# A change to a kernel

A Trainium2 kernel in raw Bass. Each change is traced through the code before it is run; then its result is given, and at the end why.

## The inputs

From the reference program:

~~~python
kernel_name = 'mk_lm_tower_d1_tok_ids1024_r4_3a3f6a'
~~~

The reference program's inputs, by name, type and shape:

~~~text
x: int32 [4, 512]
L0_tok_W: float32 [50257, 256]
L0_attn_Wq: float32 [256, 256]
L0_attn_bq: float32 [256]
L0_attn_Wk: float32 [256, 256]
L0_attn_bk: float32 [256]
L0_attn_Wv: float32 [256, 256]
L0_attn_bv: float32 [256]
L0_attn_Wo: float32 [256, 256]
L0_attn_bo: float32 [256]
L0_ffn_W_qkv: float32 [256, 768]
L0_ffn_b_qkv: float32 [768]
L0_ffn_W_gate: float32 [256, 8]
L0_ffn_b_gate: float32 [8]
L0_ffn_W_experts: float32 [8, 256, 256]
L0_ffn_b_experts: float32 [8, 256]
~~~

## The kernel

This version passes the check below. Parts that the changes do not touch are left out, as marked.

~~~python
from contextlib import ExitStack
import numpy as np
import concourse.bass as bass
from concourse import mybir
F32 = mybir.dt.float32
BF16 = mybir.dt.bfloat16
I32 = mybir.dt.int32
U32 = mybir.dt.uint32
ALU = mybir.AluOpType
ACT = mybir.ActivationFunctionType
AX = mybir.AxisListType
P = 128
B = 4
T = 512
NT = T // P
D = 256
NC = D // P
H = 16
HD = D // H
G = 4
GH = H // G
E = 8
TOP_K = 2
PARTS = 3
K_OF_Q = (3, 2, 1)
NB = sum(K_OF_Q)
SHIFT_ROW = NB * HD
KROWS = SHIFT_ROW + 2
VW = 32
# ... lines 30 to 36 left out
LOCAL, FULL = 0, 1
# ... lines 38 to 43 left out
START_ROWS, START_SHIFT = 27, 32
STAGES = ((LOCAL, 0), (LOCAL, 1), (LOCAL, 2), (FULL, 0), (LOCAL, 3), (FULL, 1), (FULL, 2), (FULL, 3))
LAST = len(STAGES) - 1
STAGE = {kb: s for s, kb in enumerate(STAGES)}
START = -1
PREPS = {
    START: (("local", 0, 0), ("local", 1, 15)),
    0: (("local", 2, 1),),
# ... lines 52 to 61 stand in the diff
X_STEP = (6, 7)
Q_STEPS = {"first": (9, 10, 11, 12), "later": (9, 11, 13, 15)}
# ... lines 64 to 81 stand in the diff
    return [sum(per_stage[STAGES[i][0]] for i in range(s)) for s in range(len(STAGES) + 1)]
# ... lines 83 to 85 left out
V_BEFORE = summed_before([len(V_STEPS[kind]) for kind in (LOCAL, FULL)])
# ... lines 87 to 96 left out
def rows_beside(s, u):
    kind = STAGES[s][0]
# ... lines 99 to 101 left out
    if s == LAST:
        return []
# ... lines 104 to 109 stand in the diff
def first_rows(t):
# ... lines 111 to 126 left out
    kind = STAGES[s][0]
# ... lines 128 to 136 left out
def prep_jobs(what, b, step):
    jobs = []
    if what in ("local", "full"):
# ... lines 140 to 150 left out
    if what == "route" and step == 0:
        jobs.append(("route", b, 0))
# ... lines 153 to 158 stand in the diff
        s, t = s - 1, HALF_SLOTS + t
        if s == START:
            return []
    jobs = [("shift", 0, 0)] if s == START and t == START_SHIFT else []
# ... lines 163 to 167 left out
    for what, b, first in PREPS[s]:
# ... lines 169 to 171 left out
    jobs = []
# ... lines 173 to 175 left out
JOBS = all_jobs()
JOB = {job: n for n, job in enumerate(JOBS)}
def tower(nc, x, tok_w, wq, bq, wk, bk, wv, bv, wo, bo, wqkv, bqkv, wg, bg, wexp, bexp, out):
    with ExitStack() as ctx:
        def sb(name, shape, dt=F32):
            return ctx.enter_context(nc.sbuf_tensor(name, shape, dt))
        def sem(name):
            return ctx.enter_context(nc.semaphore(name))
        ids = sb("ids", [P, B * NT], I32)
        h = sb("h", [P, B * NT, D])
# ... lines 186 to 192 stand in the diff
        w_v = sb("w_v", [P, NC, D])
        w_o = sb("w_o", [P, NC, D])
        w_qkv = sb("w_qkv", [P, NC, 3 * D + E])
        w_exp = [w_q, w_k, w_v] + [sb(f"w_exp{k}", [P, NC, D]) for k in range(W_RING - 3)]
        xs = [sb(f"xs{k}", [P, 2, D]) for k in range(X_RING)]
        xsT = [sb(f"xsT{k}", [P, 2 * NC * P]) for k in (0, 1)]
        ys = [sb(f"ys{k}", [P, 2, D]) for k in range(Y_RING)]
# ... lines 200 to 205 left out
        rest = sb("rest", [P, 2, T])
        QS = [sb(f"QS{k}", [P, H, T], BF16) for k in (0, 1)]
        KS = [sb(f"KS{k}", [P, H, T], BF16) for k in (0, 1)]
        VS = [sb(f"VS{k}", [P, NT, VCOLS]) for k in range(3)]
        prob = sb("prob", [P, 2, GH, T])
        prob_local = prob[:, :, :, :].rearrange("p s i (a w) -> p s a i w", a=2)
# ... lines 212 to 219 stand in the diff
        rden = sb("rden", [P, NT, GH])
# ... lines 221 to 240 left out
        before = sb("before", [P, E, E])
        rank = sb("rank", [P, NT, E])
        chosen = sb("chosen", [P, NT, E])
        comb = [sb(f"comb{k}", [P, NT, E]) for k in (0, 1)]
# ... lines 245 to 251 stand in the diff
        row_int = sb("row_int", [P, 1], I32)
        tile_no = sb("tile_no", [P, EXPERT_TILES])
        tile_slot = sb("tile_slot", [P, EXPERT_TILES])
        row_no = sb("row_no", [P, 1])
        over = sb("over", [P, E, BLOCKS])
        blocks = sb("blocks", [P, E])
        earlier = sb("earlier", [P, E, E])
# ... lines 259 to 265 stand in the diff
        tile_row = sb("tile_row", [P, EXPERT_TILES])
        w_rows = sb("w_rows", [P, EXPERT_TILES], I32)
        SC = [ctx.enter_context(nc.psum_tensor(f"SC{i}", [P, T], F32)) for i in (0, 1)]
        ST = [ctx.enter_context(nc.psum_tensor(f"ST{i}", [P, T], F32)) for i in range(3)]
# ... lines 270 to 276 stand in the diff
        s_w = sem("qkv_weights_loaded")
# ... lines 278 to 289 left out
        s_qk_ps = sem("qk_in_psum")
        s_part1 = sem("part1")
        s_rest = sem("rest")
        s_part2 = sem("part2")
        s_part3 = sem("part3")
        s_v_ps = sem("v_in_psum")
# ... lines 296 to 318 left out
        s_gs = sem("gate_steps")
        s_gexp = sem("gate_exp")
        s_comb = sem("comb")
# ... lines 322 to 324 left out
        s_yb = sem("biases_added")
        s_iota = sem("numbers_set")
        s_no = sem("numbers_as_floats")
        s_filled = sem("sorted_rows_zeroed")
        s_sel = sem("experts_selected")
        s_route_ps = sem("counts_in_psum")
        s_route = sem("route_steps")
        s_sorted = [sem(f"rows_sorted{b}") for b in range(B)]
        s_xs = [sem(f"sorted_rows_loaded{k}") for k in range(X_RING)]
        s_xs_ps = sem("sorted_rows_turned")
        s_xsT = sem("xsT")
        s_w_exp = [sem(f"expert_weights{k}") for k in range(W_RING)]
        s_ex_ps = sem("experts_in_psum")
        s_ys = sem("ys")
# ... lines 339 to 344 stand in the diff
        STACK_PIECES = 2 * PARTS
        STACK_LOADS = 16 * STACK_PIECES
        STACK_SLOT = 2
        block = ctx.enter_context(nc.Block())
# ... lines 349 to 360 stand in the diff
        def _(sp):
            sp.dma_start(ids[:, :], x).then_inc(s_ids, 16)
            for dst, src in ((w_q, wq), (w_k, wk), (w_v, wv)):
                sp.dma_start(dst[:, :, :], src.rearrange("(c p) n -> p c n", p=P)).then_inc(s_w, 16)
            for j, src in enumerate((bq, bk)):
                for c in range(NC):
                    sp.dma_start(qk_bias[LOCAL][:, j, c:c + 1], src[c * P:(c + 1) * P].unsqueeze(1)).then_inc(s_w, 16)
# ... lines 368 to 398 left out
            def shift_rows(group):
                s, g = group // G, group % G
                sp.wait_ge(s_shT, group + 1)
                for j in range(2):
                    sp.dma_start(QS[s % 2][SHIFT_ROW + j:SHIFT_ROW + j + 1, g * GH:(g + 1) * GH, :],
                                 shiftT[j * GH:(j + 1) * GH, :]).then_inc(s_shrow, 16)
# ... lines 405 to 411 stand in the diff
                    p = STAGE[(LOCAL, FULL)[what == "full"], b]
# ... lines 413 to 415 left out
                        write_parts(p, 1)
# ... lines 417 to 442 stand in the diff
                for what, b, first in PREPS[START]:
                    prep(what, b, t - first)
# ... lines 445 to 448 left out
            for s in range(len(STAGES)):
                kind, b = STAGES[s]
                for u in range(UNITS):
# ... lines 452 to 460 left out
                    if s == 3 and u == 0:
                        sp.wait_ge(s_iota, 3)
# ... lines 463 to 475 stand in the diff
            pool.memset(minus_half[:, :], -0.5).then_inc(s_zero, 1)
# ... lines 477 to 480 left out
            pool.memset(before[:, :, :], 1.0).then_inc(s_zero, 1)
# ... lines 482 to 497 left out
            def expert_constants():
                pool.iota(tile_int[:, :], [[1, EXPERT_TILES]], base=0, channel_multiplier=0).then_inc(s_iota, 1)
                pool.iota(row_int[:, :], [[0, 1]], base=0, channel_multiplier=1).then_inc(s_iota, 1)
                pool.memset(ys[0][:, 0, :], 0.0).then_inc(s_iota, 1)
                pool.memset(ones_bf[:, :], 1.0).then_inc(s_no, 1)
                pool.wait_ge(s_iota, 3)
                pool.tensor_copy(tile_no[:, :], tile_int[:, :]).then_inc(s_no, 1)
                pool.tensor_copy(row_no[:, :], row_int[:, :]).then_inc(s_no, 1)
                pool.wait_ge(s_no, 3)
# ... lines 507 to 552 stand in the diff
                pool.tensor_tensor(var_eps[:, :], var[:, :], eps[:, :], ALU.add).then_inc(s_eps, 1)
# ... lines 554 to 564 left out
            def mask(s, u):
                pool.wait_ge(s_prob, SCORES_BEFORE[s] + BANKS[LOCAL] * (u + 1))
                own = prob_local[:, u % 2, u // 2 % 2, :, 0:P]
                pool.affine_select(out=own, in_=own, compare_op=ALU.is_ge, fill=0.0, base=0,
                                   pattern=[[0, GH], [1, P]], channel_multiplier=-1).then_inc(s_masked, 1)
# ... lines 570 to 577 stand in the diff
            def prep(what, b, step):
                if what in ("local", "full"):
# ... lines 580 to 585 left out
                    if what == "local" and step == q_step(p)[3] + 4:
# ... lines 587 to 602 stand in the diff
                if t == 8:
# ... lines 604 to 629 left out
        def _(act):
# ... lines 631 to 637 left out
            def second_part(p, i):
                act.wait_ge(s_rest, at(p, 4, i + 1))
                act.copy(parts[:, i, 1, :], rest[:, i % 2, :]).then_inc(s_part2, 1)
# ... lines 641 to 649 stand in the diff
                    act.wait_ge(s_qk_ps, at(p, 4, 0))
                act.copy(xT_of(p)[:, c, :], bank_of(("x", p, c))[:, :]).then_inc(s_xT, 1)
            def copy_AO(b, c):
                act.wait_ge(s_ao_ps, at(b, NC, c + 1))
                if b in (0, 2):
                    act.wait_ge(s_qk_ps, at(STAGE[LOCAL, b // 2 + 2], 4, 4))
# ... lines 656 to 667 stand in the diff
                    act.wait_ge(s_shrow, 32 * group)
                turned = bank_of(("shift", group, 0))[:, :].bitcast(BF16)
                act.copy(shiftT[:, :], turned[0:2 * GH, 0:T]).then_inc(s_shT, 1)
# ... lines 671 to 693 left out
            def prep(what, b, step):
                if what in ("local", "full"):
                    p = STAGE[(LOCAL, FULL)[what == "full"], b]
                    for c in range(NC):
# ... lines 698 to 704 stand in the diff
                            second_part(p, i)
# ... lines 706 to 708 left out
                    if what == "full" and step == COMB_STEP:
# ... lines 710 to 712 left out
                        act.copy(combT[:, :], bank_of(("comb", b, 0))[0:E, :]).then_inc(s_combT, 1)
# ... lines 714 to 716 left out
                            copy_AO(b, c)
# ... lines 718 to 724 stand in the diff
            for t in range(START_SLOTS):
# ... lines 726 to 751 left out
        def _(dve):
# ... lines 753 to 759 left out
            def mean_var(p):
# ... lines 761 to 770 left out
                dve.scalar_tensor_tensor(out=var[:, :], in0=var[:, :], scalar=1.0 / D, in1=apart[:, :],
                                         op0=ALU.mult, op1=ALU.add).then_inc(s_mv, 1)
            def norm_apply(p, t):
                kind, b = STAGES[p]
                if t == 0:
# ... lines 776 to 783 stand in the diff
# ... lines 784 to 854 left out
            def add_projected(b, j):
                dve.wait_ge(s_hb, at(b, NT, NT))
                dve.wait_ge(s_wo_ps, at(b, 2, j + 1))
                rows = h[:, b * NT + 2 * j:b * NT + 2 * j + 2, :]
                dve.tensor_tensor(rows, bank_of(("wo", b, j))[:, :].rearrange("p (t n) -> p t n", t=2), rows,
# ... lines 860 to 868 stand in the diff
            def gate_weights(b, quarter):
# ... lines 870 to 885 left out
                if quarter == 3:
                    gate_step(b, dve.scalar_tensor_tensor(out=chosen[:, :, :], in0=rank[:, :, :],
                                                          scalar=TOP_K - 0.5, in1=gexp[:, :, :], op0=ALU.is_lt,
# ... lines 889 to 899 stand in the diff
                                                       ALU.is_equal), 13 + k)
# ... lines 901 to 961 stand in the diff
                for k in range(TOP_K):
# ... lines 963 to 969 stand in the diff
                    p = STAGE[(LOCAL, FULL)[what == "full"], b]
# ... lines 971 to 986 left out
                if what == "out":
                    for j in range(2):
                        if step == WO_STEP[j]:
# ... lines 990 to 1001 stand in the diff
                    if name == "q":
                        leave_rest(of, i)
                    if name == "o":
                        normalise(of)
# ... lines 1006 to 1014 stand in the diff
                    prep(what, b, t - first)
# ... lines 1016 to 1037 left out
        def _(pe):
            def claim(job):
                n = JOB[job]
                if n >= 2:
                    name, of, i = JOBS[n - 2]
                    if name == "shift":
                        pe.wait_ge(s_shT, of + 1)
                    if name == "o":
                        pe.wait_ge(s_norm, of + 1)
                    if name == "x":
                        pe.wait_ge(s_xT, at(of, NC, i + 1))
                    if name == "q":
                        pe.wait_ge(s_rest, at(of, 4, i + 1))
# ... lines 1051 to 1057 stand in the diff
                        pe.wait_ge(s_h2, at(of, 2, i + 1))
                    if name == "comb":
                        pe.wait_ge(s_combT, of + 1)
# ... lines 1061 to 1071 stand in the diff
                    pe.matmul(OB[:, 0:D], ident[:, :], w_q[:, 0, :], start=True, stop=True)
            def turn_x(p, c):
                bank = claim(("x", p, c))
                for t in range(NT):
                    pe.wait_ge(s_xn, at(p, NT, t + 1))
                    mm = pe.transpose(bank[:, t * P:(t + 1) * P], xn_of(p)[:, t, c * P:(c + 1) * P], ident[:, :])
# ... lines 1078 to 1123 left out
            def project_out(b, j, between):
                bank = claim(("wo", b, j))
                pe.wait_ge(s_ao, at(b, NC, NC))
                for t in (2 * j, 2 * j + 1):
                    if t == 2 * j + 1:
                        between()
                    for c in range(NC):
# ... lines 1131 to 1141 stand in the diff
                for t in range(PAIR_TILES):
                    mm = pe.matmul(cols[:, t + 1:, :], ones_bf[:, :],
# ... lines 1144 to 1172 stand in the diff
                pe.wait_ge(s_sh, group + 1)
                for t in range(NT):
                    mm = pe.transpose(turned[0:2 * GH, t * P:(t + 1) * P], shift[:, t, :], ident_bf[:, :])
                mm.then_inc(s_shT_ps, 1)
# ... lines 1177 to 1182 left out
            def half_slot(s, t, rows):
                rows = list(rows)
                def between():
                    while rows:
                        row_scores(*rows.pop(0))
                for n, (name, of, i) in enumerate(half_slot_jobs(s, t)):
# ... lines 1189 to 1204 left out
                    if name == "comb":
                        turn_comb(of)
# ... lines 1207 to 1217 stand in the diff
                n = TILES[kind]
# ... lines 1219 to 1326 left out
~~~

## The check

Each version is built for the chip and then run in the instruction-level simulator with its race detector on. The run must end, and the outputs must be finite and agree with the reference within bounds. A version can fail by a data race, a semaphore race, a deadlock, NaN or inf, wrong values, a read of memory that it has not written, or a refusal by the build. The simulator fills memory that was never written with NaN and refuses most reads of bytes that still belong to an earlier tile.

## Change 1, to the kernel above

~~~diff
--- before.py
+++ after.py
@@ -52,10 +52,10 @@
     1: (("out", 0, 0), ("full", 0, 9)),
     2: (("full", 0, -23), ("out", 1, 0), ("local", 3, 9)),
     3: (("out", 2, 0), ("full", 1, 9)),
-    4: (("full", 1, -23), ("route", 0, 1), ("full", 2, 1), ("experts", 0, 33)),
-    5: (("experts", 0, 1), ("out", 3, 0), ("full", 3, 9), ("combine", 0, 30)),
-    6: (("full", 3, -23), ("combine", 0, -2), ("route", 1, 1), ("experts", 1, 19), ("combine", 1, 21)),
-    7: (("experts", 1, -13), ("combine", 1, -11), ("combine", 2, 16), ("combine", 3, 20)),
+    4: (("full", 1, -23), ("full", 2, 1), ("route", 0, 28), ("dense", 2, 32)),
+    5: (("route", 0, -4), ("dense", 2, 0), ("out", 3, 0), ("full", 3, 9), ("experts", 0, 36)),
+    6: (("full", 3, -23), ("experts", 0, 4), ("dense", 3, 33)),
+    7: (("experts", 0, -28), ("dense", 3, 1), ("combine", 0, 2), ("combine", 1, 10)),
 }
 START_SLOTS = 36
 HALF_SLOTS = 2 * UNITS
@@ -64,18 +64,20 @@
 V_STEPS = {"first": (13, 14), LOCAL: (10, 12), FULL: (8, 8, 9, 10)}
 GATE_STEP, COMB_STEP, EB_STEP = 10, 22, (25, 27)
 AO_STEP, WO_STEP = (2, 6), (8, 9)
-GATE_STEPS = 16
-READ_LATER = ("q", "ex", "o", "eb", "route")
-PAIR_TILES = 2 * NT
+GATE_STEPS, DENSE_GATE_STEPS = 16, 12
+READ_LATER = ("q", "ex", "dx", "o", "eb", "route")
+SPARSE = 2
+PAIR_TILES = SPARSE * NT
 EXPERT_TILES = 2 * PAIR_TILES + E
 TILE_JOBS = EXPERT_TILES // 2
 BLOCKS = 2 * NT * 2
 ROUTE_STEPS = 13
 SCATTER_STEP = 4
-SCATTERS = (1, 2)
-GATHERS = (1, 1, 2, 2)
-W_RING, X_RING, Y_RING = 6, 3, 3
-LOAD_STEP, W_STEP, STORE_STEP, ADD_STEP = -4, -3, 6, 5
+DENSE_JOBS = 2 * E
+W_RING, X_RING, Y_RING = 5, 3, 2
+LOAD_STEP, W_STEP, DENSE_W_STEP, STORE_STEP, ADD_STEP = -4, -3, -8, 6, 6
+EX_BEFORE = {2: 0, 0: DENSE_JOBS, 3: DENSE_JOBS + TILE_JOBS}
+W_BEFORE = {2: 0, 0: E, 3: E + EXPERT_TILES}
 def at(b, per_batch, k):
     return b * per_batch + k
 def summed_before(per_stage):
@@ -104,6 +106,14 @@
     after = STAGES[s + 1][0]
     first, end = (-(-TILES[after] * LEAD[after] * (head - H + j) // LEAD[kind]) for j in (0, 1))
     return [(s + 1, k) for k in range(first, end)]
+def gate_step_no(b, k):
+    return GATE_STEPS * min(b, SPARSE) + DENSE_GATE_STEPS * max(b - SPARSE, 0) + k
+def last_bank(n):
+    if n < W_BEFORE[0]:
+        return 2 * n + 1
+    if n < W_BEFORE[3]:
+        return EX_BEFORE[0] + (n - W_BEFORE[0]) // 2
+    return EX_BEFORE[3] + 2 * (n - W_BEFORE[3]) + 1
 def begun(s, t):
     per = BANKS[STAGES[s][0]]
     return SCORES_BEFORE[s] + per * (t // 2) + per // 2 * (t % 2) + 1
@@ -153,6 +163,8 @@
     if what == "experts":
         jobs += [(name, b, i) for name, first in (("xs", 0), ("ex", 2)) for i in range(TILE_JOBS)
                  if step == first + 2 * i]
+    if what == "dense":
+        jobs += [("dx", b, i) for i in range(DENSE_JOBS) if step == 2 * i]
     return jobs
 def half_slot_jobs(s, t):
     if s > START and t < 0:
@@ -186,7 +198,7 @@
         xn_local = sb("xn_local", [P, NT, D])
         xn_full = [sb(f"xn_full{k}", [P, NT, D]) for k in (0, 1)]
         xT_local = sb("xT_local", [P, NC, T])
-        xT_full = sb("xT_full", [P, NC, T])
+        xT_full = [sb(f"xT_full{k}", [P, NC, T]) for k in (0, 1)]
         AOT = xT_local
         w_q = sb("w_q", [P, NC, D])
         w_k = sb("w_k", [P, NC, D])
@@ -212,8 +224,8 @@
         OT = sb("OT", [P, T])
         AO = sb("AO", [P, NT, D])
         AF = AO
-        y = [buffer[:, k, :].rearrange("p (k d) -> p k d", k=TOP_K) for buffer in (xT_local, xT_full, rest)
-             for k in (0, 1)]
+        y = [buffer[:, k, :].rearrange("p (k d) -> p k d", k=TOP_K) for buffer in (xT_local, rest)
+             for k in (0, 1)] + xs
         neg_max = [sb(f"neg_max{k}", [P, NT, H]) for k in (0, 1)]
         shift = sb("shift", [P, NT, 2 * GH], BF16)
         shiftT = sb("shiftT", [2 * GH, T], BF16)
@@ -245,7 +257,7 @@
         sel = sb("sel", [P, PAIR_TILES, E], BF16)
         pick = sb("pick", [P, PAIR_TILES, TOP_K, E])
         picked = sb("picked", [P, PAIR_TILES, TOP_K, E])
-        weight = [sb(f"weight{k}", [P, PAIR_TILES, TOP_K]) for k in (0, 1)]
+        weight = sb("weight", [P, PAIR_TILES, TOP_K])
         tri = sb("tri", [P, P], BF16)
         ones_bf = sb("ones_bf", [P, P], BF16)
         tile_int = sb("tile_int", [P, EXPERT_TILES], I32)
@@ -259,7 +271,7 @@
         base = sb("base", [P, E])
         position = sb("position", [P, PAIR_TILES, E])
         slot_f = sb("slot_f", [P, PAIR_TILES, TOP_K])
-        slots = [sb(f"slots{k}", [P, PAIR_TILES, TOP_K], I32) for k in (0, 1)]
+        slots = sb("slots", [P, PAIR_TILES, TOP_K], I32)
         ends = sb("ends", [P, E])
         ended = sb("ended", [P, EXPERT_TILES, E])
         tile_expert = sb("tile_expert", [P, EXPERT_TILES])
@@ -270,7 +282,7 @@
         OB = ctx.enter_context(nc.psum_tensor("OB", [P, T], F32))
         R = [ctx.enter_context(nc.psum_tensor(f"R{i}", [P, T], F32)) for i in (0, 1)]
         x_sorted = nc.dram_tensor("x_sorted", [EXPERT_TILES * P, D], F32).ap()
-        y_sorted = [nc.dram_tensor(f"y_sorted{k}", [EXPERT_TILES * P, D], F32).ap() for k in (0, 1)]
+        y_sorted = nc.dram_tensor("y_sorted", [EXPERT_TILES * P, D], F32).ap()
         scratch = [nc.dram_tensor(f"scratch{s}", [4, HD, PARTS, 8, T], BF16).ap() for s in range(len(STAGES))]
         s_ids = sem("ids_loaded")
         s_rows = [sem(f"rows_gathered{b}") for b in range(B)]
@@ -339,6 +351,8 @@
         s_stored = [sem(f"ys_stored{k}") for k in range(Y_RING)]
         s_y = [sem(f"outputs_gathered{k}") for k in range(len(y))]
         s_moe = sem("expert_output_added")
+        s_dense = sem("dense_output_added")
+        s_w_dense = [sem(f"dense_weights{k}") for k in range(W_RING)]
         s_yadd = sem("attention_added")
         s_out = sem("output_written")
         QK_LOADS, OTHER_LOADS = 9, 10
@@ -349,12 +363,13 @@
         def bank_of(job):
             return R[JOB[job] % 2]
         def xT_of(p):
-            return xT_local if STAGES[p][0] == LOCAL else xT_full
+            kind, b = STAGES[p]
+            return xT_local if kind == LOCAL else xT_full[b % 2]
         def xn_of(p):
             kind, b = STAGES[p]
-            return xn_local if kind == LOCAL or b == 2 else xn_full[b % 3]
-        def routed(q, k):
-            return at(q, ROUTE_STEPS, k)
+            return xn_local if kind == LOCAL or b >= SPARSE else xn_full[b]
+        def dense_no(b, e):
+            return at(b - SPARSE, E, e)
         def ring_count(n, ring):
             return 16 * (n // ring + 1)
         @block.sync
@@ -405,7 +420,10 @@
             out_v = out.rearrange("b (w p) d -> b p w d", p=P)
             def write_out(b):
                 sp.wait_ge(s_yadd, at(b, G, G))
-                sp.wait_ge(s_moe, at(b, 2 * NT, 2 * NT))
+                if b < SPARSE:
+                    sp.wait_ge(s_moe, at(b, 2 * NT, 2 * NT))
+                else:
+                    sp.wait_ge(s_dense, at(b - SPARSE, NT * E, NT * E))
                 sp.dma_start(out_v[b], h[:, b * NT:(b + 1) * NT, :]).then_inc(s_out, 16)
             def prep(what, b, step):
                 if what in ("local", "full"):
@@ -417,26 +435,37 @@
                 if what == "experts":
                     for i in range(TILE_JOBS):
                         if step == LOAD_STEP + 2 * i:
-                            load_sorted(b, i)
+                            load_sorted(i)
                         if step == STORE_STEP + 2 * i:
-                            store_outputs(b, i)
+                            store_outputs(i)
+                if what == "dense":
+                    for e in range(E):
+                        if step == DENSE_W_STEP + 4 * e:
+                            load_weights(b, e)
             def zero_sorted(j):
                 sp.dma_start(x_sorted[j * P:(j + 1) * P, :], ys[0][:, 0, :]).then_inc(s_filled, 16)
-            def load_sorted(q, i):
-                n = at(q, TILE_JOBS, i)
+            def load_sorted(i):
                 if i == 0:
-                    for b in (2 * q, 2 * q + 1):
+                    for b in range(SPARSE):
                         sp.wait_ge(s_sorted[b], 16 * NT * TOP_K)
-                if n >= X_RING:
-                    sp.wait_ge(s_xs_ps, n - X_RING + 1)
-                sp.dma_start(xs[n % X_RING][:, :, :],
+                if i >= X_RING:
+                    sp.wait_ge(s_xs_ps, i - X_RING + 1)
+                sp.dma_start(xs[i % X_RING][:, :, :],
                              x_sorted[2 * i * P:2 * (i + 1) * P, :].rearrange("(j p) d -> p j d", p=P))\
-                    .then_inc(s_xs[n % X_RING], 16)
-            def store_outputs(q, i):
-                n = at(q, TILE_JOBS, i)
-                sp.wait_ge(s_ys, n + 1)
-                sp.dma_start(y_sorted[q][2 * i * P:2 * (i + 1) * P, :].rearrange("(j p) d -> p j d", p=P),
-                             ys[n % Y_RING][:, :, :]).then_inc(s_stored[n % Y_RING], 16)
+                    .then_inc(s_xs[i % X_RING], 16)
+            def store_outputs(i):
+                sp.wait_ge(s_ys, i + 1)
+                sp.dma_start(y_sorted[2 * i * P:2 * (i + 1) * P, :].rearrange("(j p) d -> p j d", p=P),
+                             ys[i % Y_RING][:, :, :]).then_inc(s_stored[i % Y_RING], 16)
+            def load_weights(b, e):
+                n = W_BEFORE[b] + e
+                if n == 0:
+                    sp.wait_ge(s_qk_ps, at(STAGE[LOCAL, B - 1], 4, 4))
+                    sp.wait_ge(s_v_ps, V_BEFORE[STAGE[LOCAL, B - 1] + 1])
+                if n >= W_RING:
+                    sp.wait_ge(s_ex_ps, last_bank(n - W_RING) + 1)
+                sp.dma_start(w_exp[n % W_RING][:, :, :], wexp[e].rearrange("(c p) n -> p c n", p=P))\
+                    .then_inc(s_w_dense[dense_no(b, e) % W_RING], 16)
             for t in range(START_SLOTS):
                 if t == START_SHIFT:
                     shift_rows(0)
@@ -463,13 +492,14 @@
                     if s == 3 and u < EXPERT_TILES // 2:
                         zero_sorted(2 * u)
                         zero_sorted(2 * u + 1)
-                    if (s, u) in ((6, 14), (7, 1), (7, 14)):
-                        write_out((s - 6) + (u == 14 and s == LAST))
+                    for b, slot in ((2, 3), (0, 8), (1, 12)):
+                        if (s, u) == (LAST, slot):
+                            write_out(b)
             write_out(B - 1)
             for m in range(2):
                 sp.wait_ge(s_written[m], 32 * PARTS * len(STAGES))
             for k in range(Y_RING):
-                sp.wait_ge(s_stored[k], ring_count(2 * TILE_JOBS - Y_RING + k, Y_RING))
+                sp.wait_ge(s_stored[k], ring_count(TILE_JOBS - Y_RING + k, Y_RING))
             sp.wait_ge(s_out, 16 * B)
         @block.gpsimd
         def _(pool):
@@ -507,46 +537,37 @@
                 pool.tensor_scalar(tile_slot[:, :], tile_no[:, :], float(P), None, ALU.mult).then_inc(s_no, 1)
                 pool.affine_select(out=tri[:, :], in_=ones_bf[:, :], compare_op=ALU.is_gt, fill=0.0, base=0,
                                    pattern=[[1, P]], channel_multiplier=-1).then_inc(s_no, 1)
-            def sort_rows(q, n):
-                b, t, k = 2 * q + n // (NT * TOP_K), n // TOP_K % NT, n % TOP_K
+            def sort_rows(n):
+                b, t, k = n // (NT * TOP_K), n // TOP_K % NT, n % TOP_K
                 if n == 0:
                     pool.wait_ge(s_filled, 16 * EXPERT_TILES)
-                    pool.wait_ge(s_route, routed(q, 8))
-                    if q > 0:
-                        pool.wait_ge(s_xs_ps, q * TILE_JOBS)
+                    pool.wait_ge(s_route, 8)
                 pool.indirect_dma_start(
-                    x_sorted, bass.IndirectOffsetOnAxis(ap=slots[q][:, b % 2 * NT + t, k:k + 1].bitcast(U32), axis=0),
+                    x_sorted, bass.IndirectOffsetOnAxis(ap=slots[:, b * NT + t, k:k + 1].bitcast(U32), axis=0),
                     xn_of(STAGE[FULL, b])[:, t, :], None).then_inc(s_sorted[b], 16)
-            def gather_weights(q, j):
-                n = at(q, EXPERT_TILES, j)
+            def gather_weights(j):
+                n = W_BEFORE[0] + j
                 if j == 0:
-                    pool.wait_ge(s_route, routed(q, 13))
-                if n == 0:
-                    pool.wait_ge(s_qk_ps, at(STAGE[LOCAL, B - 1], 4, 4))
-                    pool.wait_ge(s_v_ps, V_BEFORE[STAGE[LOCAL, B - 1] + 1])
-                if n >= W_RING:
-                    pool.wait_ge(s_ex_ps, (n - W_RING) // 2 + 1)
+                    pool.wait_ge(s_route, 13)
+                pool.wait_ge(s_ex_ps, last_bank(n - W_RING) + 1)
                 pool.indirect_dma_start(
                     w_exp[n % W_RING][:, :, :].rearrange("p c n -> p (c n)"), None,
                     wexp.rearrange("e (p c) n -> (e p) (c n)", c=NC),
                     bass.IndirectOffsetOnAxis(ap=w_rows[:, j:j + 1].bitcast(U32), axis=0),
-                ).then_inc(s_w_exp[n % W_RING], 16)
-            def gather_output(b, t, k):
-                q, n = b // 2, b * NT + t
+                ).then_inc(s_w_exp[j % W_RING], 16)
+            def gather_output(n, k):
                 if n == 0 and k == 0:
                     p = STAGE[FULL, B - 1]
                     pool.wait_ge(s_wo_ps, at(B - 1, 2, 2))
-                    pool.wait_ge(s_v_ps, V_BEFORE[p + 1])
-                    pool.wait_ge(s_qk_ps, at(p, 4, 4))
                     pool.wait_ge(s_part2, at(p, 4, 4))
-                if b % 2 == 0 and t == 0 and k == 0:
+                    pool.wait_ge(s_xs_ps, TILE_JOBS)
                     for j in range(Y_RING):
-                        pool.wait_ge(s_stored[j], ring_count((q + 1) * TILE_JOBS - Y_RING + j, Y_RING))
+                        pool.wait_ge(s_stored[j], ring_count(TILE_JOBS - Y_RING + j, Y_RING))
                 if n >= len(y) and k == 0:
                     pool.wait_ge(s_moe, 2 * (n - len(y) + 1))
                 pool.indirect_dma_start(
-                    y[n % len(y)][:, k, :], None, y_sorted[q],
-                    bass.IndirectOffsetOnAxis(ap=slots[q][:, b % 2 * NT + t, k:k + 1].bitcast(U32), axis=0),
+                    y[n % len(y)][:, k, :], None, y_sorted,
+                    bass.IndirectOffsetOnAxis(ap=slots[:, n, k:k + 1].bitcast(U32), axis=0),
                 ).then_inc(s_y[n % len(y)], 16)
             def inv_std(p):
                 pool.wait_ge(s_mv, at(p, 2, 2))
@@ -570,8 +591,8 @@
             def add_attention(b, g):
                 pool.wait_ge(s_norm, G * STAGE[FULL, b] + g + 1)
                 pool.wait_ge(s_yb, at(b, 2, 2))
-                if b == B - 1:
-                    pool.wait_ge(s_moe, at(b, 2 * NT, 2 * NT))
+                if b >= SPARSE:
+                    pool.wait_ge(s_dense, at(b - SPARSE, NT * E, NT * E))
                 columns = slice(g * GH * HD, (g + 1) * GH * HD)
                 rows = h[:, b * NT:(b + 1) * NT, columns]
                 pool.tensor_tensor(rows, rows, AF[:, :, columns], ALU.add).then_inc(s_yadd, 1)
@@ -587,16 +608,16 @@
                         add_bo(b)
                 if what == "route":
                     for n in range(PAIR_TILES * TOP_K):
-                        if step == SCATTER_STEP + n // SCATTERS[b]:
-                            sort_rows(b, n)
+                        if step == SCATTER_STEP + n:
+                            sort_rows(n)
                 if what == "experts":
                     for j in range(EXPERT_TILES):
                         if step == W_STEP + j:
-                            gather_weights(b, j)
+                            gather_weights(j)
                 if what == "combine":
                     for n in range(NT * TOP_K):
-                        if step == n // GATHERS[b]:
-                            gather_output(b, n // TOP_K, n % TOP_K)
+                        if step == n:
+                            gather_output(b * NT + n // TOP_K, n % TOP_K)
             for t in range(START_SLOTS):
                 if t == 2:
                     gather(1)
@@ -641,9 +662,9 @@
             def copy_x(p, c):
                 kind, b = STAGES[p]
                 act.wait_ge(s_x_ps, at(p, NC, c + 1))
-                if kind == FULL and b > 0:
-                    act.wait_ge(s_qk_ps, at(STAGE[FULL, b - 1], 4, 4))
-                    act.wait_ge(s_v_ps, V_BEFORE[STAGE[FULL, b - 1] + 1])
+                if kind == FULL and b > 1:
+                    act.wait_ge(s_qk_ps, at(STAGE[FULL, b - 2], 4, 4))
+                    act.wait_ge(s_v_ps, V_BEFORE[STAGE[FULL, b - 2] + 1])
                 if kind == LOCAL and b == 3:
                     act.wait_ge(s_wo_ps, at(1, 2, 2))
                 elif kind == LOCAL and b > 0:
@@ -656,12 +677,11 @@
                 else:
                     act.wait_ge(s_wo_ps, at(b, 2, 0))
                 act.copy(AOT[:, c, :], bank_of(("ao", b, c))[:, :]).then_inc(s_ao, 1)
-            def copy_sorted(q, i):
-                n = at(q, TILE_JOBS, i)
-                act.wait_ge(s_xs_ps, n + 1)
-                if n >= 2:
-                    act.wait_ge(s_ex_ps, n - 1)
-                act.copy(xsT[n % 2][:, :], bank_of(("xs", q, i))[:, :]).then_inc(s_xsT, 1)
+            def copy_sorted(i):
+                act.wait_ge(s_xs_ps, i + 1)
+                if i >= 2:
+                    act.wait_ge(s_ex_ps, EX_BEFORE[0] + i - 1)
+                act.copy(xsT[i % 2][:, :], bank_of(("xs", 0, i))[:, :]).then_inc(s_xsT, 1)
             def copy_shift(group):
                 act.wait_ge(s_shT_ps, group + 1)
                 if group > 0:
@@ -698,7 +718,7 @@
                         if step == X_STEP[c]:
                             copy_x(p, c)
                     if what == "full" and step == GATE_STEP + 1:
-                        act.wait_ge(s_gs, at(b, GATE_STEPS, 6))
+                        act.wait_ge(s_gs, gate_step_no(b, 6))
                         act.activation(gexp[:, :, :], logit[:, :, :], ACT.Exp).then_inc(s_gexp, 1)
                     for i in range(4):
                         if step == q_step(p)[i] + 2:
@@ -718,7 +738,7 @@
                 if what == "experts":
                     for i in range(TILE_JOBS):
                         if step == 2 * i:
-                            copy_sorted(b, i)
+                            copy_sorted(i)
             act.wait_ge(s_zero, 2)
             act.activation(first_exp[:, :], eps[:, :], ACT.Exp)
             act.wait_ge(s_w, 16 * QK_LOADS)
@@ -776,8 +796,6 @@
                     dve.wait_ge(s_rstd, p + 1)
                     if p > 0:
                         dve.wait_ge(s_x_ps, at(p, NC, 0))
-                    if (kind, b) == (FULL, 3):
-                        dve.wait_ge(s_sorted[0], 16 * NT * TOP_K)
                 dve.tensor_scalar(xn_of(p)[:, t, :], h[:, b * NT + t, :], mean[:, t:t + 1], rstd[:, t:t + 1],
                                   ALU.subtract, ALU.mult).then_inc(s_xn, 1)
             def leave_rest(p, i):
@@ -860,9 +878,9 @@
                                   ALU.add).then_inc(s_h2, 1)
             def gate_step(b, ins, k):
                 ins.then_inc(s_gs, 1)
-                dve.wait_ge(s_gs, at(b, GATE_STEPS, k))
+                dve.wait_ge(s_gs, gate_step_no(b, k))
             def gate_logits(b):
-                dve.wait_ge(s_gs, at(b, GATE_STEPS, NT))
+                dve.wait_ge(s_gs, gate_step_no(b, NT))
                 gate_step(b, dve.tensor_reduce(neg_top[:, :], logit[:, :, :], AX.X, ALU.max, negate=True), 5)
                 gate_step(b, dve.tensor_tensor(logit[:, :, :], logit[:, :, :],
                                                neg_top[:, :].unsqueeze(2).to_broadcast([P, NT, E]), ALU.add), 6)
@@ -889,11 +907,9 @@
                                                           op1=ALU.mult), 12)
                     dve.tensor_tensor(comb[b % 2][:, :, :], chosen[:, :, :],
                                       grec[:, :].unsqueeze(2).to_broadcast([P, NT, E]), ALU.mult).then_inc(s_comb, 1)
-                if quarter == 4:
-                    q, tiles = b // 2, slice(b % 2 * NT, (b % 2 + 1) * NT)
+                if quarter == 4 and b < SPARSE:
+                    tiles = slice(b * NT, (b + 1) * NT)
                     dve.wait_ge(s_comb, b + 1)
-                    if q > 0:
-                        dve.wait_ge(s_route_ps, q)
                     dve.tensor_scalar(sel[:, tiles, :], rank[:, :, :], TOP_K - 0.5, None, ALU.is_lt).then_inc(s_sel, 1)
                     for k in range(TOP_K):
                         gate_step(b, dve.tensor_scalar(pick[:, tiles, k, :], rank[:, :, :], float(k), None,
@@ -901,61 +917,68 @@
                     gate_step(b, dve.tensor_tensor(picked[:, tiles, :, :], pick[:, tiles, :, :],
                                                    comb[b % 2][:, :, :].unsqueeze(2).to_broadcast([P, NT, TOP_K, E]),
                                                    ALU.mult), 15)
-                    gate_step(b, dve.tensor_reduce(weight[q][:, tiles, :], picked[:, tiles, :, :], AX.X, ALU.add), 16)
-            def route_step(q, ins, k):
+                    gate_step(b, dve.tensor_reduce(weight[:, tiles, :], picked[:, tiles, :, :], AX.X, ALU.add), 16)
+            def route_step(ins, k):
                 ins.then_inc(s_route, 1)
-                dve.wait_ge(s_route, routed(q, k))
-            def expert_blocks(q):
-                dve.wait_ge(s_route_ps, q + 1)
-                if q == 0:
-                    dve.wait_ge(s_no, 5)
-                cols = bank_of(("route", q, 0))[:, 0:(PAIR_TILES + 1) * E].rearrange("p (t e) -> p t e", e=E)
-                route_step(q, dve.tensor_tensor(
+                dve.wait_ge(s_route, k)
+            def expert_blocks():
+                dve.wait_ge(s_route_ps, 1)
+                dve.wait_ge(s_no, 5)
+                cols = bank_of(("route", 0, 0))[:, 0:(PAIR_TILES + 1) * E].rearrange("p (t e) -> p t e", e=E)
+                route_step(dve.tensor_tensor(
                     over[:, :, :], cols[:, PAIR_TILES, :].unsqueeze(2).to_broadcast([P, E, BLOCKS]),
                     tile_slot[:, 0:BLOCKS].unsqueeze(1).to_broadcast([P, E, BLOCKS]), ALU.is_gt), 1)
-                route_step(q, dve.tensor_reduce(blocks[:, :], over[:, :, :], AX.X, ALU.add), 2)
-                route_step(q, dve.tensor_tensor(earlier[:, :, :], before[:, :, :],
+                route_step(dve.tensor_reduce(blocks[:, :], over[:, :, :], AX.X, ALU.add), 2)
+                route_step(dve.tensor_tensor(earlier[:, :, :], before[:, :, :],
                                                 blocks[:, :].unsqueeze(1).to_broadcast([P, E, E]), ALU.mult), 3)
-                route_step(q, dve.tensor_reduce(base[:, :], earlier[:, :, :], AX.X, ALU.add), 4)
-                route_step(q, dve.scalar_tensor_tensor(
+                route_step(dve.tensor_reduce(base[:, :], earlier[:, :, :], AX.X, ALU.add), 4)
+                route_step(dve.scalar_tensor_tensor(
                     out=position[:, :, :], in0=base[:, :].unsqueeze(1).to_broadcast([P, PAIR_TILES, E]),
                     scalar=float(P), in1=cols[:, 0:PAIR_TILES, :], op0=ALU.mult, op1=ALU.add), 5)
-            def row_slots(q):
-                route_step(q, dve.tensor_tensor(
+            def row_slots():
+                route_step(dve.tensor_tensor(
                     picked[:, :, :, :], pick[:, :, :, :],
                     position[:, :, :].unsqueeze(2).to_broadcast([P, PAIR_TILES, TOP_K, E]), ALU.mult), 6)
-                route_step(q, dve.tensor_reduce(slot_f[:, :, :], picked[:, :, :, :], AX.X, ALU.add), 7)
-                route_step(q, dve.tensor_copy(slots[q][:, :, :], slot_f[:, :, :]), 8)
-            def tile_experts(q):
-                route_step(q, dve.tensor_tensor(ends[:, :], base[:, :], blocks[:, :], ALU.add), 9)
-                route_step(q, dve.tensor_tensor(
+                route_step(dve.tensor_reduce(slot_f[:, :, :], picked[:, :, :, :], AX.X, ALU.add), 7)
+                route_step(dve.tensor_copy(slots[:, :, :], slot_f[:, :, :]), 8)
+            def tile_experts():
+                route_step(dve.tensor_tensor(ends[:, :], base[:, :], blocks[:, :], ALU.add), 9)
+                route_step(dve.tensor_tensor(
                     ended[:, :, :], ends[:, :].unsqueeze(1).to_broadcast([P, EXPERT_TILES, E]),
                     tile_no[:, :].unsqueeze(2).to_broadcast([P, EXPERT_TILES, E]), ALU.is_le), 10)
-                route_step(q, dve.tensor_reduce(tile_expert[:, :], ended[:, :, :], AX.X, ALU.add), 11)
-                route_step(q, dve.tensor_scalar(tile_row[:, :], tile_expert[:, :], E - 1.0, float(P), ALU.min,
+                route_step(dve.tensor_reduce(tile_expert[:, :], ended[:, :, :], AX.X, ALU.add), 11)
+                route_step(dve.tensor_scalar(tile_row[:, :], tile_expert[:, :], E - 1.0, float(P), ALU.min,
                                                 ALU.mult), 12)
-                if q > 0:
-                    for k in range(W_RING):
-                        dve.wait_ge(s_w_exp[k], ring_count(q * EXPERT_TILES - W_RING + k, W_RING))
-                route_step(q, dve.tensor_scalar(w_rows[:, :], tile_row[:, :], row_no[:, 0:1], None, ALU.add), 13)
+                route_step(dve.tensor_scalar(w_rows[:, :], tile_row[:, :], row_no[:, 0:1], None, ALU.add), 13)
             def add_biases(b, j):
                 dve.wait_ge(s_eb_ps, at(b, 2, j + 1))
                 rows = h[:, b * NT + 2 * j:b * NT + 2 * j + 2, :]
                 dve.tensor_tensor(rows, bank_of(("eb", b, j))[:, :].rearrange("p (t n) -> p t n", t=2), rows,
                                   ALU.add).then_inc(s_yb, 1)
-            def keep_outputs(q, i):
-                n = at(q, TILE_JOBS, i)
-                dve.wait_ge(s_ex_ps, n + 1)
-                if n == 0:
+            def keep_outputs(i):
+                dve.wait_ge(s_ex_ps, EX_BEFORE[0] + i + 1)
+                if i == 0:
                     dve.wait_ge(s_filled, 16 * EXPERT_TILES)
-                if n >= Y_RING:
-                    dve.wait_ge(s_stored[n % Y_RING], ring_count(n - Y_RING, Y_RING))
-                dve.tensor_copy(ys[n % Y_RING][:, :, :],
-                                bank_of(("ex", q, i))[:, :].rearrange("p (j d) -> p j d", j=2)).then_inc(s_ys, 1)
+                if i >= Y_RING:
+                    dve.wait_ge(s_stored[i % Y_RING], ring_count(i - Y_RING, Y_RING))
+                dve.tensor_copy(ys[i % Y_RING][:, :, :],
+                                bank_of(("ex", 0, i))[:, :].rearrange("p (j d) -> p j d", j=2)).then_inc(s_ys, 1)
+            def add_expert(b, i):
+                e, first = i // 2, i % 2 * 2
+                dve.wait_ge(s_ex_ps, EX_BEFORE[b] + i + 1)
+                if e == 0:
+                    dve.wait_ge(s_yb, at(b, 2, first // 2 + 1))
+                    dve.wait_ge(s_comb, b + 1)
+                else:
+                    dve.wait_ge(s_dense, at(b - SPARSE, NT * E, 2 * (i - 2) + 2))
+                for t in (first, first + 1):
+                    rows = h[:, b * NT + t, :]
+                    dve.scalar_tensor_tensor(out=rows, in0=bank_of(("dx", b, i))[:, t % 2 * D:(t % 2 + 1) * D],
+                                             scalar=comb[b % 2][:, t, e:e + 1], in1=rows,
+                                             op0=ALU.mult, op1=ALU.add).then_inc(s_dense, 1)
             def add_outputs(b, t):
                 n = b * NT + t
-                if b < B - 1:
-                    dve.wait_ge(s_yadd, at(b, G, G))
+                dve.wait_ge(s_yadd, at(b, G, G))
                 dve.wait_ge(s_yb, at(b, 2, 2))
                 dve.wait_ge(s_y[n % len(y)], 2 * ring_count(n, len(y)))
                 rows = h[:, n, :]
@@ -963,7 +986,7 @@
                     if k > 0:
                         dve.wait_ge(s_moe, 2 * n + k)
                     dve.scalar_tensor_tensor(out=rows, in0=y[n % len(y)][:, k, :],
-                                             scalar=weight[b // 2][:, b % 2 * NT + t, k:k + 1], in1=rows,
+                                             scalar=weight[:, n, k:k + 1], in1=rows,
                                              op0=ALU.mult, op1=ALU.add).then_inc(s_moe, 1)
             def prep(what, b, step):
                 if what in ("local", "full"):
@@ -990,12 +1013,12 @@
                             add_projected(b, j)
                 if what == "route":
                     if step == 2:
-                        row_slots(b)
+                        row_slots()
                     if step == 3:
-                        tile_experts(b)
+                        tile_experts()
                 if what == "combine":
                     for t in range(NT):
-                        if step == ADD_STEP + t * TOP_K // GATHERS[b]:
+                        if step == ADD_STEP + TOP_K * t:
                             add_outputs(b, t)
             def half_slot(s, t, rows):
                 for name, of, i in half_slot_jobs(s, t - 1):
@@ -1006,9 +1029,11 @@
                     if name == "eb":
                         add_biases(of, i)
                     if name == "ex":
-                        keep_outputs(of, i)
+                        keep_outputs(i)
+                    if name == "dx":
+                        add_expert(of, i)
                     if name == "route":
-                        expert_blocks(of)
+                        expert_blocks()
                 for step in rows:
                     maxima(*step)
                 for what, b, first in PREPS[s]:
@@ -1051,7 +1076,7 @@
                     if name == "v":
                         pe.wait_ge(s_v, V_BEFORE[of] + i + 1)
                         if STAGES[of][0] == FULL:
-                            pe.wait_ge(s_gs, at(STAGES[of][1], GATE_STEPS, i + 1))
+                            pe.wait_ge(s_gs, gate_step_no(STAGES[of][1], i + 1))
                     if name == "ao":
                         pe.wait_ge(s_ao, at(of, NC, i + 1))
                     if name == "wo":
@@ -1061,11 +1086,13 @@
                     if name == "eb":
                         pe.wait_ge(s_yb, at(of, 2, i + 1))
                     if name == "route":
-                        pe.wait_ge(s_route, routed(of, 5))
+                        pe.wait_ge(s_route, 5)
                     if name == "xs":
-                        pe.wait_ge(s_xsT, at(of, TILE_JOBS, i + 1))
+                        pe.wait_ge(s_xsT, i + 1)
                     if name == "ex":
-                        pe.wait_ge(s_ys, at(of, TILE_JOBS, i + 1))
+                        pe.wait_ge(s_ys, i + 1)
+                    if name == "dx":
+                        pe.wait_ge(s_dense, at(of - SPARSE, NT * E, 2 * (i + 1)))
                 return bank_of(job)
             def keep_warm(n):
                 for _ in range(n):
@@ -1131,11 +1158,10 @@
                         mm = pe.matmul(bank[:, (t % 2) * D:(t % 2 + 1) * D], AOT[:, c, t * P:(t + 1) * P], w_o[:, c, :],
                                        start=(c == 0), stop=(c == NC - 1))
                 mm.then_inc(s_wo_ps, 1)
-            def count_rows(q):
-                bank = claim(("route", q, 0))
-                if q == 0:
-                    pe.wait_ge(s_no, 5)
-                pe.wait_ge(s_sel, 2 * (q + 1))
+            def count_rows():
+                bank = claim(("route", 0, 0))
+                pe.wait_ge(s_no, 5)
+                pe.wait_ge(s_sel, SPARSE)
                 cols = bank[:, 0:(PAIR_TILES + 1) * E].rearrange("p (t e) -> p t e", e=E)
                 pe.matmul(cols[:, 0:PAIR_TILES, :], tri[:, :], sel[:, :, :], start=True, stop=False,
                           skip_group_check=True)
@@ -1144,29 +1170,39 @@
                                    sel[:, t:t + 1, :].to_broadcast([P, PAIR_TILES - t, E]), start=False,
                                    stop=(t == PAIR_TILES - 1), skip_group_check=True)
                 mm.then_inc(s_route_ps, 1)
-            def turn_sorted(q, i):
-                n = at(q, TILE_JOBS, i)
-                bank = claim(("xs", q, i))
-                pe.wait_ge(s_xs[n % X_RING], ring_count(n, X_RING))
+            def turn_sorted(i):
+                bank = claim(("xs", 0, i))
+                pe.wait_ge(s_xs[i % X_RING], ring_count(i, X_RING))
                 for j in range(2):
-                    rows = xs[n % X_RING][:, j, :].rearrange("s (p c) -> s c p", c=NC)
+                    rows = xs[i % X_RING][:, j, :].rearrange("s (p c) -> s c p", c=NC)
                     for c in range(NC):
                         first = (NC * j + c) * P
                         mm = pe.transpose(bank[:, first:first + P], rows[:, c, :], ident[:, :])
                 mm.then_inc(s_xs_ps, 1)
-            def expert(q, i, between):
-                n = at(q, TILE_JOBS, i)
-                bank = claim(("ex", q, i))
-                pe.wait_ge(s_xsT, n + 1)
+            def expert(i, between):
+                bank = claim(("ex", 0, i))
+                pe.wait_ge(s_xsT, i + 1)
                 for j in range(2):
                     if j == 1:
                         between()
-                    w = 2 * n + j
-                    pe.wait_ge(s_w_exp[w % W_RING], ring_count(w, W_RING))
+                    n = W_BEFORE[0] + 2 * i + j
+                    pe.wait_ge(s_w_exp[(2 * i + j) % W_RING], ring_count(2 * i + j, W_RING))
                     for c in range(NC):
                         first = (NC * j + c) * P
-                        mm = pe.matmul(bank[:, j * D:(j + 1) * D], xsT[n % 2][:, first:first + P],
-                                       w_exp[w % W_RING][:, c, :], start=(c == 0), stop=(c == NC - 1))
+                        mm = pe.matmul(bank[:, j * D:(j + 1) * D], xsT[i % 2][:, first:first + P],
+                                       w_exp[n % W_RING][:, c, :], start=(c == 0), stop=(c == NC - 1))
+                mm.then_inc(s_ex_ps, 1)
+            def dense_expert(b, i, between):
+                bank = claim(("dx", b, i))
+                n, first = W_BEFORE[b] + i // 2, i % 2 * 2
+                m = dense_no(b, i // 2)
+                pe.wait_ge(s_w_dense[m % W_RING], ring_count(m, W_RING))
+                for t in (first, first + 1):
+                    if t == first + 1:
+                        between()
+                    for c in range(NC):
+                        mm = pe.matmul(bank[:, t % 2 * D:(t % 2 + 1) * D], xT_full[b % 2][:, c, t * P:(t + 1) * P],
+                                       w_exp[n % W_RING][:, c, :], start=(c == 0), stop=(c == NC - 1))
                 mm.then_inc(s_ex_ps, 1)
             def turn_shift(group):
                 turned = claim(("shift", group, 0))[:, :].bitcast(BF16)
@@ -1207,11 +1243,13 @@
                     if name == "eb":
                         expert_bias(of, i)
                     if name == "route":
-                        count_rows(of)
+                        count_rows()
                     if name == "xs":
-                        turn_sorted(of, i)
+                        turn_sorted(i)
                     if name == "ex":
-                        expert(of, i, between)
+                        expert(i, between)
+                    if name == "dx":
+                        dense_expert(of, i, between)
                 between()
             def row_scores(s, k):
                 kind = STAGES[s][0]
~~~

### Trace

1. Diff in order.
- PREPS: route, experts and combine are rescheduled, and dense is new.
- Constants: SPARSE=2, so PAIR_TILES=8, EXPERT_TILES=24, TILE_JOBS=12, DENSE_JOBS=16. W_RING becomes 5 and Y_RING 2. EX_BEFORE is {2:0, 0:16, 3:28} and W_BEFORE is {2:0, 0:8, 3:32}.
- Helpers and jobs: `gate_step_no`, `last_bank`, new jobs "dx" on banks R.
- Buffers: `xT_full` doubled; `y` is now 2 of xT_local, 2 of rest and 3 of xs; `weight`, `slots`, `y_sorted` single.
- Semaphores: `s_dense`, `s_w_dense[5]`.
- sync: `load_weights`, `write_out` moved. gpsimd: scatter, gathers, `add_attention` waits. ACT: `copy_x`, `copy_sorted`.
- DVE: the norm wait is dropped, gate counts change, `add_expert` is added. PE: `dense_expert` and the claims.

2. Schedule. HALF_SLOTS is 32, since entries shift by 32 from stage to stage (9 becomes -23). Dense 2 starts at stage 5 t=0, so dx i is at t=2i, the last at 30. Its weight loads at step -8+4e begin at stage 4 t=24, where `("dense", 2, 32)` gives step -8. Experts start at stage 6 t=4: ex i at step 2+2i, the last at t=28; store 11 at step 28 is stage 7 t=0, present through `("experts", 0, -28)`. Dense 3 runs at stage 7 t=1..31, with its first load at stage 6 t=25. The order of `s_ex_ps` increments is thus 16 dx, 12 ex, 16 dx, which matches EX_BEFORE.

3. Weight ring. Slots are n%5. Load n=0 waits `s_qk_ps` 20 and the V count of local 3, so w_q, w_k and w_v are free; n=1..4 follow on the same queue after those waits. n=5 waits last_bank(0)+1=2, which is dx 0 and 1. Sparse j=0 is n=8: last_bank(3)+1=8. n=13: last_bank(8)+1=17, the first ex. n=32: last_bank(27)=16+19//2=25, so 26. n=37: last_bank(32)=29, so 30. Each is the last reader of the slot.
PE waits by j for `s_w_exp` and by m for `s_w_dense`; m=8 uses semaphore 3 at ring_count 32, matching m=3 then m=8. Two DMAs in flight never share one of these semaphores, because the later load waits for a PE job that already waited for the earlier one.

4. Could the ring stall itself? ex i stands at step 2i+2. Gather j=2i+1 stands at step 2i-2 and waits for ex i-2, also at step 2i-2. The two meet without a cycle. `keep_outputs(i)` waits for store i-2 when Y_RING is 2; that store is at step 2i+2, while the keep is at 2i+3. Store i-2 waits `s_ys` i-1, already earned.

5. xT_full[0] holds batch 2 until the end; `copy_x` for b=2 waits QK and V of batch 0, for b=3 those of batch 1, the previous owners of each half. Nothing writes either buffer afterwards, and `y` no longer contains them. Weight layout `(c p) n` agrees with xT's [p, c, t]; the sorted path keeps `(p c)` on both sides.

6. xn. Batches 2 and 3 now use xn_local. The dropped `s_sorted[0]` wait protected xn_full[0], which full 3 no longer touches. The WAR on xn_local is held by `s_x_ps` at 2p, so full 3 waits for 14, all earlier turns. xn_full[0] and [1] survive until the scatters at stage 5 t=0..15.

7. y. Are bytes of xs still in use at the first gather? `pool.wait_ge(s_xs_ps, TILE_JOBS)` waits for all 12 turns. xT_local is covered by `s_wo_ps` 8. rest is covered by `s_part2`, and the `s_stored` counts (both 96) lead back through keep 11 on DVE. The removed QK and V waits served xT_full. n=7 waits `s_moe` 2 and its `s_y[0]` wait is 64. Its gather falls at t=16, after add 0 at t=8.

8. Gate counts. Batches 0 and 1 take 16 steps, 2 and 3 take 12: bases 0, 16, 32, 44. Quarter 4 was where DVE waited `s_comb` for every batch; batch 2 loses that. Can batch 3 overwrite `chosen` or `grec` while the comb product reads them? `add_expert(2, 0)` waits `s_comb` 3 on DVE near stage 5 t=1, and gate work of batch 3 starts about t=19. Ordered.

9. add_expert. Operands: one PSUM input, one SBUF row, a [P,1] fp32 scalar; the Trainium skill's PSUM page allows VectorE one PSUM tensor input. Job i and i-2 touch the same rows; the wait is base+2(i-1), which includes both adds of i-2. The first job waits `s_yb` and `s_comb`. The claim waits 2(i+1), and batch 3 adds 32, equal to 16 jobs times 2. `add_attention` for b>=2 waits for the whole batch.

10. Could gpsimd block on `s_dense` 64 before issuing combine gathers? The old code waited for all of `s_moe` there, with batch 3 gathers at t=20..23, so that point must lie after them; the new last gather is at t=17. sync: write_out(2) at slot 3 needs `s_yadd` 12; write_out(0) at slot 8 needs `s_moe` 8, from the add at t=14; write_out(1) at slot 12 needs 16, from t=22. None of these waits on a later sync command.

11. Bank order. In stage 5, q of full 3 (t=18, 20, 22, 24) now meets dx, also even. Both are read a half slot later, which is why "dx" joins READ_LATER. Two such jobs use two banks. A third late-read job, "o", in the same half slot would make PE wait for the next DVE half slot; the lines placing "o" are left out. The same holds for the DVE tail that must read dx 15, issued at stage 7 t=31. Neither can be settled from printed lines.

12. Space per partition: xT_full +4096, one weight buffer -2048, one ys -2048, and slots and weight shrink. The total does not grow. Semaphores grow by five.

13. No fault follows from the printed lines. The riskiest new access is the gather into xs as `y`, closed by `pool.wait_ge(s_xs_ps, TILE_JOBS)`. The remaining risk is a hang from the job order or from the final dx read in unseen lines. The forecast is a pass.

Verdict before the run: it passes the check (chance of passing: 77 in 100).

### Result

The version deadlocked.

~~~text
DeadlockException: Deadlock detected!
simulate(): machine quiescent with 6 timeline(s) still parked — deadlock:
  Core 0: PL is stuck at I-1518 (TensorTensor, kernel.py:598): dense_output_added (Sem190) is 62 and must be >= 64. Everything found on this core that adds to it has run; DVE I-4800 (TensorScalarPtr, kernel.py:976) is the last in program order.
  Core 0: SP is stuck at I-820 (EventSemaphore, just before kernel.py:427): attention_added (Sem196) is 12 and must be >= 16. PL I-1518 (TensorTensor, kernel.py:598) would add 1, but PL is stuck at it; 3 more instructions would add to it.
  Core 0: ACT is stuck at I-8914 (EventSemaphore, just after kernel.py:695): barrier_Pool_Activation_PE_DVE_SP_release (Sem97) is 0 and must be >= 1. PL I-8923 (EventSemaphore) would add 4, but comes 12 instructions after I-1518, where PL is stuck.
  Core 0: DVE is stuck at I-8918 (EventSemaphore, just after kernel.py:870): barrier_Pool_Activation_PE_DVE_SP_release (Sem97) is 0 and must be >= 1. PL I-8923 (EventSemaphore) would add 4, but comes 12 instructions after I-1518, where PL is stuck.
  Core 0: PE is stuck at I-8916 (EventSemaphore, just after kernel.py:1217): barrier_Pool_Activation_PE_DVE_SP_release (Sem97) is 0 and must be >= 1. PL I-8923 (EventSemaphore) would add 4, but comes 12 instructions after I-1518, where PL is stuck.
~~~

## Trying a fix

Step 11 flagged this tail. Pool waits for `dense_output_added` 64 but gets 62: one job's two adds are missing. DVE's printed loop reads `half_slot_jobs(s, t - 1)`, so dx 15 at stage 7 t=31, placed by `("dense", 3, 1)`, likely has no reader. It must stand at t=30.

~~~diff
--- before.py
+++ after.py
@@ -55,6 +55,6 @@
     4: (("full", 1, -23), ("full", 2, 1), ("route", 0, 28), ("dense", 2, 32)),
     5: (("route", 0, -4), ("dense", 2, 0), ("out", 3, 0), ("full", 3, 9), ("experts", 0, 36)),
-    6: (("full", 3, -23), ("experts", 0, 4), ("dense", 3, 33)),
-    7: (("experts", 0, -28), ("dense", 3, 1), ("combine", 0, 2), ("combine", 1, 10)),
+    6: (("full", 3, -23), ("experts", 0, 4), ("dense", 3, 32)),
+    7: (("experts", 0, -28), ("dense", 3, 0), ("combine", 0, 2), ("combine", 1, 10)),
 }
 START_SLOTS = 36
~~~

With dense 3 at 0, dx 15 stands at t=30 and DVE reads it at t=31, giving 64. Batch 2 already ran on the same even half slots. The first weight load moves to stage 6 t=24 and waits for ex 9 there; store 7 precedes it on the queue, so no cycle shows. No buffer grows. Jobs in left-out lines, such as "o", could still collide, but a pass is likely. Chance of passing: 83 in 100.

The patched version passed the check.

The pass confirms that dx 15 lacked a half slot after it in which DVE reads it. The patch, not run on a chip, cures the fault and keeps the dense path. It gives up the half slot between ex 9 and batch 3's first weight load. "It must stand at t=30" is too strong: t=30 is the latest half slot of that lagging loop, and an earlier one, or a DVE read after the last stage, would serve. That no such read stood there was a guess at left-out lines.

## Why change 1 failed

The rule comes from the code: a job in `READ_LATER` is read one half slot after PE issues it, so the last one needs a half slot left in the last stage, or a read after it. Before the change the last "ex" fell at t = -13+24 = 11 of stage 7, and its read at t=12 existed. A chip would be harmed too (not run): the Trainium skill's page on debugging hangs names an unsatisfiable semaphore wait as a cause of hangs.

The trace in hindsight. Step 11 went wrong. It noticed "the DVE tail that must read dx 15, issued at stage 7 t=31" and then set it aside as not settled. The printed lines gave strong evidence: `half_slot_jobs(s, t - 1)` is DVE's read of such jobs, `HALF_SLOTS = 2 * UNITS` is 32 by step 2's own shift, and s == LAST has no successor whose t=0 would fetch t=31. The diff shows no read added after the last stage, and the old schedule needed none for its last "ex".

Step 9 assumed the missing fact by counting "16 jobs times 2" for batch 3 as if every job were read. Counting reads half slot by half slot gives 15 jobs, or 30. Step 10 asked only whether the `s_dense` 64 wait stood after the gathers, not whether 64 is ever reached, and its clearance of the sync queue did not reach the final `write_out(B - 1)`. Step 13's "No fault follows from the printed lines" gave the evidence named above no weight. The ring, gate and weight counts in steps 3, 4, 7 and 8 hold on recount.

To carry over. When a software-pipelined schedule is moved and one engine consumes a job one slot after another engine issues it, find the slot of the last job in the last stage and check that the consumer's slot exists or that a read follows the last stage. Count the increments from emitted reads, not from the number of jobs.
